# A change to a kernel

A Trainium2 kernel in raw Bass. Each change is traced through the code before it is run; then its result is given, and at the end why.

## The inputs

The reference program's inputs, by name, type and shape:

~~~text
x: float32 [3125, 64]
src: int32 [100000]
dst: int32 [100000]
edge_weight: float32 [100000]
L1_gnn_W_self: float32 [64, 64]
L1_gnn_b_self: float32 [64]
L1_gnn_W_neigh: float32 [64, 64]
L1_gnn_b_neigh: float32 [64]
L2_gnn_Wxz: float32 [3, 64, 64]
L2_gnn_bxz: float32 [64]
L2_gnn_Whz: float32 [3, 64, 64]
L2_gnn_bhz: float32 [64]
L2_gnn_Wxr: float32 [3, 64, 64]
L2_gnn_bxr: float32 [64]
L2_gnn_Whr: float32 [3, 64, 64]
L2_gnn_bhr: float32 [64]
L2_gnn_Wxh: float32 [3, 64, 64]
L2_gnn_bxh: float32 [64]
L2_gnn_Whh: float32 [3, 64, 64]
L2_gnn_bhh: float32 [64]
L3_gnn_qTrans: float32 [64, 64]
L3_gnn_kTrans: float32 [64, 64]
L3_gnn_vTrans: float32 [64, 64]
~~~

## The kernel

This version passes the check below. Parts that the changes do not touch are left out, as marked.

~~~python
import math
from contextlib import ExitStack
import concourse.bass as bass
from concourse import mybir
P = 128
N = 3125
D = 64
E = 100000
HEADS = 4
HD = D // HEADS
T = -(-N // P)
NR = T * P
LAST = N - (T - 1) * P
G = 10
GE = G * P
NG = -(-E // GE)
ECP = NG * G
EDGE_TILES = -(-E // P)
WHOLE_TILES = E // P
REST = E - WHOLE_TILES * P
CHUNK_TILES = -(-ECP // P)
TAIL = 2
OWN_AT = [sum(G - i for i in range(j)) * P for j in range(G + 1)]
CELLS = NR * NR
TILE_CELLS = NR * P
ZEROED_AHEAD = 2
LOAD_EVERY = 2
LOADS_FROM = T - ZEROED_AHEAD
assert NG % 2 and LOADS_FROM + LOAD_EVERY * (T - 1) <= NG
PAD = NR - 1
BANK = 512
CHUNKS = [(c, min(BANK, NR - c)) for c in range(0, NR, BANK)]
PAIRS = T // 2
NPROP = 6
PIECE = 5
# ... lines 36 to 63 left out
def place_rows(eng, k, parts_dram, side, n, placed):
    cols = slice(CHUNKS[n][0], sum(CHUNKS[n]))
    for i, part in enumerate((QPART, KPART)[side]):
        eng.dma_start(rows_of(k)[side][i * HD:(i + 1) * HD, :, cols],
                      parts_dram[part, side, :, :, cols].rearrange("h d n -> d h n")).then_inc(placed[n], 16)
def gnn_layers(nc, x, src, dst, edge_weight, W_self, b_self, W_neigh, b_neigh,
               Wxz, bxz, bhz, Wxh, bxh, bhh, qTrans, kTrans, vTrans, out):
    with ExitStack() as ctx:
        def sb(name, shape, dt, c=ctx):
            return c.enter_context(nc.sbuf_tensor(name, shape, dt))
        table = nc.dram_tensor("table", [CELLS + GE, 2], F32, kind="Internal").ap()
        weights_dram = nc.dram_tensor("weights_dram", [NR * NR], F32, kind="Internal").ap()
        counts_dram = nc.dram_tensor("counts_dram", [NR * NR], F32, kind="Internal").ap()
# ... lines 77 to 93 left out
        parts_dram = nc.dram_tensor("parts_dram", [3, 2, HEADS, HD, NR], BF16, kind="Internal").ap()
        rows_stored, q_placed, k_placed = [[ctx.enter_context(nc.semaphore(f"{name}{n}")) for n in range(len(CHUNKS))]
                                           for name in ("rows_stored", "q_placed", "k_placed")]
        with ExitStack() as c:
            tables_and_products(nc, c, k, sb, table, weights_dram, counts_dram, x, src, dst, edge_weight,
# ... lines 99 to 102 left out
def tiles_of(n):
    c0, w = CHUNKS[n]
    return slice(c0 // P, (c0 + w) // P)
# ... lines 106 to 125 left out
def tables_and_products(nc, c, k, sb, table, weights_dram, counts_dram, x_in, src, dst, edge_weight,
                        W_self, b_self, W_neigh, b_neigh, Wxz, bxz, bhz, Wxh, bxh, bhh, qTrans, kTrans, vTrans,
                        parts_dram, rows_stored, q_placed, k_placed):
    def sem(name):
        return c.enter_context(nc.semaphore(name))
# ... lines 131 to 136 left out
    ZEROS = 2 * NR // 4
# ... lines 138 to 141 left out
    keys, dst_row, dst_tile, w_e = [take([P, ECP], F32) for _ in range(4)]
    parts = take([P, ECP, 6], BF16)
# ... lines 144 to 150 left out
    cells = k["held"][:, 0:2 * NR].rearrange("p (s c two) -> p s c two", c=P, two=2)
    w_whole = k["held"][:, 2 * NR:3 * NR].rearrange("p (q f) -> p q f", q=PIECES)
    w_runs = w_whole[:, :, 0:PIECE * P]
    w_rows = w_runs.rearrange("p q (s c) -> p q s c", c=P)
    zeros = acc[:].rearrange("p t f -> p (t f)")
    take = carver(k["held"][:, 3 * NR:4 * NR])
# ... lines 157 to 165 left out
    tiles_iota, partition = take([P, T], F32), take([P, 1], F32)
# ... lines 167 to 176 left out
    term = sb("term", [P, 4, 2 * D], F32, c)
    halves_sum = sb("halves_sum", [P, D], F32, c)
    gates = (acc, h)
    centred = term[:, :, D:2 * D]
    rest = term[:].rearrange("p t f -> p (t f)")
    squares = c_both[:, 0].rearrange("p q f -> p (q f)")[:, 0:T * D].rearrange("p (t f) -> p t f", f=D)
    piece = [4, PIECE, P]
    ring = ring_area[:].rearrange("p (q j s c) -> p q j s c", q=PIECES, s=PIECE, c=P)
    held = k["held"][:].rearrange("p (q j s c) -> p q j s c", q=PIECES, s=PIECE, c=P)
    kept = kept_area[:].rearrange("p (q j s c) -> p q j s c", q=4, s=PIECE, c=P)
    second = c_both[:, 1].rearrange("p q f -> p (q f)")
    spare = second[:, 0:math.prod(piece)]
    resident = [[held[:, q] for q in range(PIECES)],
                [kept[:, q] for q in range(4)] + [spare.rearrange("p (j s c) -> p j s c", s=PIECE, c=P)]]
    h_t = second[0:D + 1, math.prod(piece):math.prod(piece) + BANK]
    last = c_rows[:, 0]
    row_parts = xs[:, 0].rearrange("p t f -> p (t f)")[:, 0:3 * BANK].bitcast(BF16).rearrange(
        "p (b n c) -> p b n c", b=2, n=3)
    clipped, scale = sb("deg_clipped", [P, 2, T], F32, c), sb("scale", [P, 7, T], F32, c)
    DINV, DIS, NDIS, INV, ROOT, TWICE, CHEB = range(7)
    banks = c.enter_context(nc.psum_tensor("banks", [P, 8, BANK], F32))
    key_row = [banks[:, 3 * b:3 * b + 3].rearrange("p a c -> p (a c)")[:, 0:GE] for b in range(2)]
    numbers = banks[:, 5, GE - 2 * BANK:]
    totals, turned = banks[:, 6:8], banks[:, 3:5]
    in_degrees = slice(8 * G, 8 * G + T)
    own_mask, all_mask = masks[:, 0:GE], masks[:, P:P + GE]
    row_numbers, tile_numbers = numbers[:, 0:P], numbers[:, P:P + T]
    NEAR, WIDE, TURN, SIDES = banks[:, 2], banks[:, 4], banks[0:D, 6], (banks[:, 7], banks[:, 3])
    PROJECTED, VALUES = (banks[:, 2], banks[:, 5]), (banks[:, 7], banks[:, 3])
    NC = len(CHUNKS)
    SMOOTH, SAGE, CHEB1, CHEB2 = (0, 1, 2), 3, 4, 5
    pads_set, edges_landed = sem("pads_set"), sem("edges_landed")
    weights_landed = sem("weights_landed")
    zeros_ready, dummies_zeroed, tiles_zeroed = sem("zeros_ready"), sem("dummies_zeroed"), sem("tiles_zeroed")
    quarter_zeroed = sem("quarter_zeroed")
    small_cleared, small_landed = sem("small_cleared"), sem("small_landed")
    dve_step, pool_step, turned_copied = sem("dve_step"), sem("pool_step"), sem("turned_copied")
    keys_ready = sem("keys_ready")
    raw_ready, edges_turned, edges_read = sem("raw_ready"), sem("edges_turned"), sem("edges_read")
# ... lines 216 to 222 stand in the diff
    later_added, last_found = sem("later_added"), sem("last_found")
    cells_ready, carry_step, carry_ready = sem("cells_ready"), sem("carry_step"), sem("carry_ready")
    body_landed, tail_landed = sem("body_landed"), sem("tail_landed")
    groups_landed, slots_free = sem("groups_landed"), sem("slots_free")
    scratch_read, counts_kept = sem("scratch_read"), sem("counts_kept")
    kept_out_stored, tail_stored, deg_summed = sem("kept_out_stored"), sem("tail_stored"), sem("deg_summed")
    turned_ready = sem("turned_ready")
    half_landed = [sem(f"half_landed{f}") for f in range(2)]
    cells_landed, w_split, c_split = sem("cells_landed"), sem("w_split"), sem("c_split")
    var_ready_a, std_ready_a = sem("var_ready_a"), sem("std_ready_a")
    w_stored, c_stored = sem("w_stored"), [sem(f"c_stored{b}") for b in range(2)]
    FILLED = CHUNK_TILES - 1
    LAST_ROWS = WHOLE_TILES - FILLED * P
    halves = (slice(0, 2 * PIECE), slice(2 * PIECE, T))
    assert {n for n in FIRST_STREAMED} | {KEPT[1], NC - 1} == set(range(NC)) and 4 * (NC - 1) == T - 1
    sums_ready, sums_read = sem("sums_ready"), sem("sums_read")
    post_filled, post_read = sem("post_filled"), sem("post_read")
    side_turned, side_copied = sem("side_turned"), sem("side_copied")
    side_filled, side_read = sem("side_filled"), sem("side_read")
    xs_ready, consts_set, post_step = sem("xs_ready"), sem("consts_set"), sem("post_step")
    var_ready, std_ready = sem("var_ready"), sem("std_ready")
    deg_ready, root_ready = sem("deg_clipped_ready"), sem("deg_root_ready")
    gate_ready, gate_done = sem("gate_ready"), sem("gate_done")
    piece_landed = [sem(f"piece_landed{q}") for q in range(PIECES)]
    piece_used = [sem(f"piece_used{q}") for q in range(PIECES)]
    kept_landed = [[sem(f"kept_landed{r}_{q}") for q in range(PIECES)] for r in range(len(KEPT))]
    last_landed = sem("last_landed")
    h_ready, h_turned, h_copied = sem("h_ready_c"), sem("h_turned_c"), sem("h_copied_c")
    projected, values_made, values_copied = sem("projected"), sem("values_made"), sem("values_copied")
    parts_step, parts_ready = sem("parts_step"), sem("parts_ready")
    def streams(prop):
        return (FIRST_STREAMED, SECOND_STREAMED)[prop] if prop < 2 else STREAMED
    def order_of(prop):
        return SECOND_ORDER if prop == 1 else tuple(range(NC))
    def all_blocks():
        return [(prop, n) for prop in range(NPROP) for n in order_of(prop)]
    def begun(prop, n):
        return 4 * n if prop == 1 and n <= NC - 2 else 0
    def source_order(prop, n):
# ... lines 262 to 273 left out
            return True, late[-1]
        return False, [s for s in source_order(prop, n) if s // PIECE == q][-1]
    def reads_ring(prop, n):
        return n in streams(prop) or (prop, n) == (1, NC - 2)
    loaded, released, counts = {}, {}, [[0, 0] for q in range(PIECES)]
    latest = [None] * PIECES
    for g, (prop, n) in enumerate(all_blocks()):
        if not reads_ring(prop, n):
            continue
        for q in pieces_of(prop, n):
            if n in streams(prop):
                loaded[prop, n, q] = (counts[q][0], latest[q])
                counts[q][0] += 1
            if last_of_piece(prop, n, q) == (False, source_order(prop, n)[-1]):
                latest[q] = (sums_ready, g + 1)
            else:
                counts[q][1] += 1
                released[prop, n, q] = True
                latest[q] = (piece_used[q], counts[q][1])
    def loads_of(n):
        return (1, SAGE) if n == KEPT[0] else (0, SAGE)
    def side_number(prop, n):
        return (prop - SAGE) * NC + n
    def turned_beside(prop, n):
        following = (prop, n + 1) if n + 1 < NC else (prop + 1, 0)
        return following if prop > 1 and following[0] in (SAGE, CHEB1) else None
    def sums_bank(g):
        prop, n = all_blocks()[g]
        return 2 + n if prop == 1 and 1 <= n <= NC - 2 else g % 2
    with nc.Block() as block:
        @block.sync
        def _(sp):
            for tile, dram, landed in ((src_i, src, edges_landed), (dst_i, dst, edges_landed),
                                       (w_raw, edge_weight, weights_landed)):
                sp.dma_start(tile[:, 0:FILLED], dram[0:FILLED * P * P].rearrange("(c t e) -> t c e", t=P, e=P)
                             ).then_inc(landed, 16)
            sp.wait_ge(pads_set, 3)
            for tile, dram, landed in ((src_i, src, edges_landed), (dst_i, dst, edges_landed),
                                       (w_raw, edge_weight, weights_landed)):
                sp.dma_start(tile[0:LAST_ROWS, FILLED],
# ... lines 314 to 319 stand in the diff
                     (self_in[:], W_self), (neigh_in[:, 0], W_neigh), (neigh_in[:, 1], W_neigh),
                     (k["qk"][:, 0:D], qTrans), (k["qk"][:, D:2 * D], kTrans), (k["v"][:], vTrans)]
            for g, w in enumerate((Wxz, Wxh)):
                cols = slice(g * D, (g + 1) * D)
                small += [(k["cheb0"][0:D, cols], w[0]), (cheb2_in[:, cols], w[2])]
                for half in range(2):
                    rows = slice(half * D, (half + 1) * D)
                    small += [(k["cheb1"][rows, cols], w[1]), (k["cheb2"][rows, cols], w[2])]
            for to, frm in small:
                sp.dma_start(to, frm).then_inc(small_landed, 16)
            row = slice(D, D + 1)
            for to, frm in ((k["w_self"][row, :], b_self), (bias_in[row, 0:D], b_neigh),
# ... lines 332 to 337 stand in the diff
            sp.wait_ge(scratch_read, 1)
            for prop in range(NPROP):
                dram = counts_dram if prop < SAGE else weights_dram
                for n in order_of(prop):
                    if prop == 0 and n < NC - 2:
                        tiles_stored(tiles_of(n).stop - 1)
                    if prop == 0 and n == NC - 2:
                        tiles_stored(KEPT_OUT - 1)
                    if n in streams(prop):
                        if prop == 1 and n == 0:
                            sp.wait_ge(kept_out_stored, 16)
                        tiles = 3 if prop == 0 and n == NC - 2 else 4
                        for q in pieces_of(prop, n):
                            free = loaded[prop, n, q][1]
                            if free:
                                sp.wait_ge(free[0], free[1])
                            part = slice(max(begun(prop, n) - q * PIECE, 0), PIECE)
                            sp.dma_start(ring[:, q, 0:tiles, part], piece_of(dram, n, q, tiles)[:, :, part]
                                         ).then_inc(piece_landed[q], 16)
                    elif n in KEPT and prop in loads_of(n):
                        r = KEPT.index(n)
                        if prop == 1:
                            sp.wait_ge(w_split, T + 1)
                            sp.wait_ge(counts_kept, 3)
                            sp.wait_ge(deg_summed, 2)
                            sp.wait_ge(w_stored, 16 * (T + 1))
                            sp.wait_ge(tail_stored, 16)
                        elif prop:
                            sp.wait_ge(sums_ready, NC * (prop - 1) + n + 1)
                        else:
                            sp.wait_ge(xs_ready, NC)
                        for q in range(PIECES):
                            if prop == 0 and q == PIECES - 1:
                                sp.wait_ge(c_stored[1], 16 * PAIRS)
                            sp.dma_start(resident[r][q], piece_of(dram, n, q)).then_inc(kept_landed[r][q], 16)
                    elif n == NC - 1 and prop == SAGE:
                        sp.wait_ge(sums_ready, NC * (prop - 1) + n + 1)
                        sp.dma_start(c_both[:, 0, :, 0:PIECE * P],
                                     by_tile(dram)[T - 1].rearrange("p (q f) -> p q f", q=PIECES)).then_inc(last_landed, 16)
        @block.scalar
        def _(act):
            act.wait_ge(zeros_ready, 1)
            act.wait_ge(edges_landed, 16 * 6)
            blocks = table[0:CELLS].rearrange("(t p c) two -> t p (c two)", p=P, c=NR)
            act.dma_start(table[CELLS:CELLS + GE].rearrange("(p j) two -> p (j two)", p=P),
                          zeros[:, 0:2 * G]).then_inc(dummies_zeroed, 16)
            def zero_tile(t):
                for quarter in range(4):
# ... lines 386 to 395 stand in the diff
                act.wait_ge(group_started, start)
                zero_tile(t)
            act.wait_ge(var_ready_a, 1)
            nc.scalar.activation(stat[:, 2], stat[:, 1], ACT.Sqrt).then_inc(std_ready_a, 1)
            whole = table[0:CELLS].rearrange("(d p f) two -> d p (f two)", d=T, p=P)
            for done in (w_stored, *c_stored):
                act.sem_inc(done, 16)
            def load(t):
                need = act.value_load(load_need[0:1, bass.ds(t, 1)], min_val=1, max_val=NG)
                act.wait_ge(groups_landed, need)
                act.dma_start(cells[:].rearrange("p s c two -> p (s c two)"),
                              whole[bass.ds(t, 1)].rearrange("a p f -> (a p) f")).then_inc(cells_landed, 16)
            def split(t, b, n):
                act.wait_ge(cells_landed, 16 * t + 16)
                act.wait_ge(w_stored, 16 * t + 16)
                act.wait_ge(c_stored[b], 16 * n + 16)
                for s in range(T):
                    ins = nc.scalar.activation(w_rows[:, s // PIECE, s % PIECE], cells[:, s, :, 0], ACT.Copy,
                                               accum_out=deg_parts[:, s, bass.ds(t, 1)])
                ins.then_inc(w_split, 1)
                nc.scalar.copy(c_both[:, b, :, 0:PIECE * P], cells[:, :, :, 1].rearrange("p (q s) c -> p q (s c)", q=PIECES)
                               ).then_inc(c_split, 1)
            def store(t, b, at_need=True):
                if at_need:
                    start = act.value_load(store_need[0:1, bass.ds(t, 1)], min_val=1, max_val=NG)
                    act.wait_ge(groups_landed, start)
                for matrix, tile, done in ((counts_dram, c_both[:, b, :, 0:PIECE * P], c_stored[b]),
                                           (weights_dram, w_runs, w_stored)):
                    act.dma_start(by_tile(matrix)[bass.ds(t, 1)].rearrange("a p (q f) -> (a p) q f", q=PIECES), tile
                                  ).then_inc(done, 16)
            def split_done(t):
                act.wait_ge(w_split, t + 1)
                act.wait_ge(c_split, t + 1)
            load(0)
            split(0, 0, 0)
            def pass_on(q, j):
                t = 4 * q + j
                split_done(t)
                load(t + 1)
# ... lines 435 to 442 left out
            nc.scalar.copy(k["w_neigh"][:], turned[:, 0, 0:D]).then_inc(turned_copied, 1)
            nc.scalar.copy(k["w_self"][0:D, :], turned[0:D, 0, D:2 * D]).then_inc(turned_copied, 1)
# ... lines 445 to 454 left out
            nc.scalar.copy(w_runs, cells[:, :, :, 0].rearrange("p (q s) c -> p q (s c)", q=PIECES)).then_inc(w_split, 1)
# ... lines 456 to 458 left out
            for f, half in enumerate(halves):
                act.dma_start(cells[:, half].rearrange("p s c two -> p (s c two)"),
# ... lines 461 to 467 left out
            for f, half in enumerate(halves):
                act.wait_ge(half_landed[f], 16)
                qs = slice(half.start // PIECE, half.stop // PIECE)
                nc.scalar.copy(w_runs[:, qs], cells[:, half, :, 0].rearrange("p (q s) c -> p q (s c)", s=PIECE)
# ... lines 472 to 487 left out
            def copy_h(n):
# ... lines 489 to 492 left out
                nc.scalar.copy(h_t[0:D, 0:w], TURN[:, 0:w]).then_inc(h_copied, 1)
            def copy_values(n):
                ts = tiles_of(n)
                act.wait_ge(values_made, n + 1)
                nc.scalar.copy(acc[:, ts], VALUES[n % 2][:, 0:CHUNKS[n][1] // P * D].rearrange("p (t f) -> p t f", f=D)
                               ).then_inc(values_copied, 1)
            def copy_turned(prop, n):
# ... lines 500 to 503 left out
                nc.scalar.copy(h_t[0:D, 0:w], TURN[:, 0:w]).then_inc(side_copied, 1)
            for prop in range(1, NPROP):
                for place, n in enumerate(order_of(prop)):
# ... lines 507 to 521 left out
                    nc.scalar.copy(y_t[:, g % 2, 0:w], banks[:, sums_bank(g), 0:w]).then_inc(sums_read, 1)
# ... lines 523 to 532 left out
        def _(dve):
# ... lines 534 to 538 left out
            nc.vector.memset(src_i[:, FILLED], PAD).then_inc(pads_set, 1)
            nc.vector.memset(dst_i[:, FILLED], PAD).then_inc(pads_set, 1)
            nc.vector.memset(w_raw[:, FILLED], 0.0).then_inc(pads_set, 1)
            nc.vector.memset(zeros, 0.0).then_inc(zeros_ready, 1)
            link(nc.vector.memset(ones_f[:], 1.0))
            nc.vector.memset(k["deg_in"][:], 0.0)
            nc.vector.memset(k["x"][:, T - 1, :], 0.0).then_inc(small_cleared, 1)
            nc.vector.memset(ones_bf[:], 1.0).then_inc(small_cleared, 1)
            nc.vector.memset(zero_bf[:], 0.0).then_inc(small_cleared, 1)
            nc.vector.memset(masks[:, P:P + GE], 1.0).then_inc(masks_set, 1)
            nc.vector.memset(parts[:], 0.0).then_inc(parts_cleared, 1)
            dve.wait_ge(edges_landed, 16 * 6)
            link(nc.vector.tensor_scalar(high_i[:], dst_i[:], P.bit_length() - 1, None, ALU.logical_shift_right))
            nc.vector.tensor_scalar(low_i[:], src_i[:], P - 1, None, ALU.bitwise_and)
            link(nc.vector.tensor_tensor(keys_raw[:], src_i[:], dst_i[:], ALU.add))
            link(nc.vector.scalar_tensor_tensor(keys_raw[:], high_i[:], float(TILE_CELLS - P), keys_raw[:],
                                                ALU.mult, ALU.add))
            nc.vector.scalar_tensor_tensor(keys_raw[:], low_i[:], float(NR - 1), keys_raw[:],
                                           ALU.mult, ALU.add).then_inc(keys_ready, 1)
            nc.vector.tensor_copy(high_raw[:], high_i[:]).then_inc(raw_ready, 1)
            link(nc.vector.tensor_scalar(dst_i[:], dst_i[:], P - 1, None, ALU.bitwise_and))
            nc.vector.tensor_copy(low_raw[:], dst_i[:]).then_inc(raw_ready, 1)
            def edges_of(to, banks, n):
                dve.wait_ge(edges_turned, n)
                nc.vector.tensor_copy(to[:], banks[:].rearrange("p a r -> p (a r)")[:, 0:ECP]).then_inc(edges_read, 1)
                dve.wait_ge(edges_read, n)
            edges_of(dst_tile, totals, 1)
            of_groups = dst_tile[:].rearrange("p (g j) -> p g j", j=G)
            nc.vector.tensor_reduce(extremes[:, 0], of_groups, AX.X, ALU.max)
            nc.vector.tensor_reduce(extremes[:, 1], of_groups, AX.X, ALU.min).then_inc(extremes_ready, 1)
            edges_of(keys, turned, 2)
            nc.vector.tensor_copy(keys_now[:].rearrange("p b j -> p (b j)"), keys[:, 0:2 * G]).then_inc(first_keys, 1)
            edges_of(dst_row, totals, 3)
            dve.wait_ge(pool_step, 8)
            nc.vector.tensor_copy(masks[:, 0:P], not_before[:]).then_inc(masks_set, 1)
            nc.vector.tensor_copy(row_numbers, rows_iota[:]).then_inc(masks_set, 1)
            dve.wait_ge(extremes_turned, 1)
            nc.vector.tensor_reduce(group_extremes[:, 0:1], turned[0:NG, 1, 0:P], AX.X, ALU.max)
            link(nc.vector.tensor_reduce(group_extremes[:, 1:2], turned[0:NG, 1, P:2 * P], AX.X, ALU.min))
            nc.vector.tensor_scalar(uses[:, 1], tiles_iota[0:NG, :], group_extremes[:, 0:1], group_less[0:NG, :],
# ... lines 579 to 585 stand in the diff
            nc.vector.tensor_reduce(tile_uses[:, 1:2], turned[0:T, 1, 2 * P:2 * P + NG], AX.X, ALU.min
                                    ).then_inc(extremes_ready, 1)
            nc.vector.tensor_scalar(schedule[:, 0], tiles_iota[0:1, :], float(LOAD_EVERY), float(LOADS_FROM),
                                    ALU.mult, ALU.add)
            nc.vector.tensor_scalar(schedule[:, 1], tiles_iota[0:1, :], float(1 - ZEROED_AHEAD), None, ALU.add)
            link(nc.vector.memset(load_at[:, T:T + 1], float(NG)))
            dve.wait_ge(extremes_turned, 3)
            link(nc.vector.tensor_tensor(load_at[:, 0:T], turned[0:1, 1, 0:T], schedule[:, 0], ALU.max))
            nc.vector.tensor_copy(load_need[:], load_at[:, 0:T]).then_inc(needs_ready, 1)
            nc.vector.tensor_scalar(store_need[:], load_at[:, 1:T + 1], 1.0, float(NG), ALU.add, ALU.min
                                    ).then_inc(needs_ready, 1)
            nc.vector.scalar_tensor_tensor(zero_need[:], turned[0:1, 1, P:P + T], float(NG + 1), schedule[:, 1],
                                           ALU.add, ALU.min).then_inc(needs_ready, 1)
            nc.vector.tensor_copy(tile_numbers, tiles_iota[:]).then_inc(masks_set, 1)
            dve.wait_ge(masks_set, 4)
            def compare_tail(g, b):
                for i in range(TAIL):
                    ins = nc.vector.scalar_tensor_tensor(
                        equal_tail[:, b, i, :], key_row[b], keys[:, bass.ds(g * G - TAIL + i, 1)], all_mask,
                        ALU.is_equal, ALU.mult, accum_out=later_tail[:, b, i:i + 1])
                ins.then_inc(tail_compared, 1)
            def compare_own(g, b, more=True, first=False):
                for j in range(G):
                    ins = nc.vector.scalar_tensor_tensor(
                        equal[b][:, OWN_AT[j]:OWN_AT[j + 1]], key_row[b][:, j * P:GE], keys[:, bass.ds(g * G + j, 1)],
                        own_mask[:, 0:GE - j * P], ALU.is_equal, ALU.mult, accum_out=later[:, b, j:j + 1])
                if more:
                    ins = nc.vector.tensor_copy(keys_now[:, b], keys[:, bass.ds((g + 2) * G, G)])
                ins.then_inc(compared, 1)
# ... lines 615 to 621 stand in the diff
                                        dst_row[:, edges].unsqueeze(2).to_broadcast([P, G, P]), ALU.is_equal)
                nc.vector.tensor_tensor(is_tile[:, b], tile_numbers.unsqueeze(1).to_broadcast([P, G, T]),
                                        dst_tile[:, edges].unsqueeze(2).to_broadcast([P, G, T]), ALU.is_equal
                                        ).then_inc(equal_ready, 1)
            def choose_cells(g, b, slot, final=False):
                dve.wait_ge(slots_free, g + 1)
                at = bass.ds(slot, 1)
                sums_of = amount[:, at].rearrange("p a j two -> p (a j) two")
                dve.wait_ge(totals_ready, g + 1)
                sums = totals[:, b, 0:8 * G].rearrange("p (j c) -> p j c", c=8)[:, :, 0:6]
                nc.vector.tensor_tensor(k["deg_in"][:], k["deg_in"][:], totals[:, b, in_degrees], ALU.add
                                        ).then_inc(degrees_added, 1)
                nc.vector.tensor_reduce(sums_of, sums.rearrange("p j (two n) -> p j two n", n=3), AX.X, ALU.add
                                        ).then_inc(totals_free, 1)
                tail = slice(G - TAIL, G)
                if not final:
                    dve.wait_ge(totals_free, g + 3)
                    nc.vector.scalar_tensor_tensor(
                        carried[:], later[:, b, tail].unsqueeze(2).to_broadcast([P, TAIL, 2]), 1.0,
                        sums_of[:, tail], ALU.is_equal, ALU.mult).then_inc(carry_step, 1)
                    dve.wait_ge(tail_compared, g + 1)
                    dve.wait_ge(carry_step, 5 * g + 1)
                    nc.vector.tensor_tensor(later[:, b, tail], later[:, b, tail], later_tail[:, 1 - b], ALU.add
                                            ).then_inc(later_added, 1)
                    dve.wait_ge(later_added, g + 1)
                nc.vector.scalar_tensor_tensor(last_rel[:], later[:, b], 1.0, keys_rel[:, b], ALU.is_equal, ALU.mult
                                               ).then_inc(last_found, 1)
                dve.wait_ge(last_found, g + 1)
                nc.vector.tensor_tensor(cell[:, at].rearrange("p a j -> p (a j)"), last_rel[:], dummy[:], ALU.add).then_inc(cells_ready, 1)
                if not final:
                    for n in range(3):
                        part = carried_parts[:, :, :, n]
                        ins = nc.vector.tensor_copy(part, carried[:])
                        if n < 2:
                            ins.then_inc(carry_step, 1)
                            dve.wait_ge(carry_step, 5 * g + 2 * n + 2)
                            nc.vector.tensor_tensor(carried[:], carried[:], part, ALU.subtract).then_inc(carry_step, 1)
                            dve.wait_ge(carry_step, 5 * g + 2 * n + 3)
                    ins.then_inc(carry_ready, 1)
            dve.sem_inc(totals_free, 2)
            dve.sem_inc(slots_free, SLOTS)
# ... lines 663 to 694 left out
            row = slice(D, D + 1)
            link(nc.vector.tensor_tensor(k["cheb0"][0:D, :], k["cheb0"][0:D, :], cheb2_in[:], ALU.subtract))
# ... lines 697 to 711 left out
            dve.sem_inc(scratch_read, 1)
# ... lines 713 to 757 left out
            def keep_counts(n):
# ... lines 759 to 765 left out
                for f, half in enumerate(halves):
                    dve.wait_ge(half_landed[f], 16)
                    qs = slice(half.start // PIECE, half.stop // PIECE)
# ... lines 769 to 785 left out
            def split_rows(n):
# ... lines 787 to 791 left out
                for i in range(3):
                    part = row_parts[:, n % 2, i, 0:w]
                    if i == 2:
                        nc.vector.tensor_copy(part, left).then_inc(parts_ready, 1)
                        break
                    nc.vector.tensor_copy(part, left).then_inc(parts_step, 1)
                    dve.wait_ge(parts_step, 4 * n + 2 * i + 1)
                    nc.vector.tensor_tensor(rest[:, 0:w], left, part, ALU.subtract).then_inc(parts_step, 1)
# ... lines 800 to 802 left out
            for prop in range(NPROP):
                for place, n in enumerate(order_of(prop)):
# ... lines 805 to 811 left out
                    if g == 0:
                        dve.wait_ge(tiles_zeroed, T)
# ... lines 814 to 847 left out
                    elif prop == CHEB1:
# ... lines 849 to 855 left out
                        for f, part in enumerate(gates):
                            cols = slice(f * D, f * D + D)
                            ins = nc.vector.tensor_tensor(part[:, ts], side[:, :, cols], term[:, 0:tiles, cols], ALU.add)
                        ins.then_inc(side_read, 1)
                        dve.wait_ge(side_read, m + 1)
                    else:
# ... lines 862 to 864 left out
                        for f, part in enumerate(gates):
                            ins = nc.vector.tensor_tensor(part[:, ts], part[:, ts], term[:, 0:tiles, f * D:f * D + D],
# ... lines 867 to 872 left out
                        dve.sem_inc(h_ready, 1)
# ... lines 874 to 877 left out
        def _(pe):
            pe.wait_ge(pool_step, 2)
            def turn_edges(tile, banks):
                for n in range(CHUNK_TILES):
                    ins = nc.tensor.transpose(banks[:, n // 4, n % 4 * P:(n % 4 + 1) * P], tile[:, n], k["ident"][:])
                ins.then_inc(edges_turned, 1)
            pe.wait_ge(raw_ready, 1)
            turn_edges(high_raw, totals)
# ... lines 886 to 888 left out
            pe.wait_ge(edges_read, 1)
            turn_edges(low_raw, totals)
            pe.wait_ge(edges_read, 2)
# ... lines 892 to 895 left out
            pe.wait_ge(edges_read, 3)
            turn_edges(w_raw, totals)
# ... lines 898 to 910 left out
            pe.wait_ge(edges_read, 4)
            def add_up(g, b, carry=True):
                pe.wait_ge(totals_free, g + 1)
                nc.tensor.matmul(totals[:, b, 0:in_degrees.stop], zero_bf[:], zero_bf[:, 0:in_degrees.stop], start=True, stop=False,
                                 skip_group_check=True)
                pe.wait_ge(equal_ready, g + 1)
                for m in range(G):
                    sums = totals[:, b, 8 * m:8 * m + 6]
# ... lines 919 to 922 left out
                for j in range(G):
                    ins = nc.tensor.matmul(totals[:, b, in_degrees], is_row[:, b, j, :], is_tile[:, b, j, :], start=False,
                                           stop=True, skip_group_check=True)
                if carry:
                    pe.wait_ge(carry_ready, g)
                    for m in range(G):
                        for i in range(TAIL):
                            ins = nc.tensor.matmul(totals[:, b, 8 * m:8 * m + 6], equal_tail[:, b, i, m * P:(m + 1) * P],
                                                   carried_parts[:, i].rearrange("p two n -> p (two n)"), start=False,
# ... lines 932 to 1064 left out
                            if g == 1:
                                pe.wait_ge(consts_set, 1)
                                pe.wait_ge(turned_copied, 2)
                            if g == NC * 2:
                                pe.wait_ge(consts_set, 2)
                            if g:
                                by_nodes(g - 1)
                            if prop in (SAGE, CHEB1):
                                beside(prop, n)
                            if turned_beside(prop, n):
                                turn_h(*turned_beside(prop, n))
                            if prop == CHEB2 and n >= 2:
                                turn_next(n - 2)
                        if prop == CHEB2 and n >= 2 and i == later:
                            project(n - 2)
                    for s in beside_first(n):
                        if prop == 0 and put_off(n, s):
                            ins = second_beside(n, s, rows_for(s))
                            if (prop, n, s // PIECE) in released and last_of_piece(prop, n, s // PIECE) == (True, s):
                                ins.then_inc(piece_used[s // PIECE], 1)
            by_nodes(NC * NPROP - 1)
            for n in (NC - 2, NC - 1):
                turn_next(n)
                project(n)
        @block.gpsimd
        def _(pool):
            pool.wait_ge(dve_step, 1)
            nc.gpsimd.affine_select(out=k["ident"][:], in_=ones_f[:], compare_op=ALU.is_equal, fill=0.0, base=0,
                                    pattern=[[-1, P]], channel_multiplier=1).then_inc(pool_step, 1)
            nc.gpsimd.affine_select(out=not_before[:], in_=ones_f[:], compare_op=ALU.is_ge, fill=0.0, base=0,
                                    pattern=[[1, P]], channel_multiplier=-1).then_inc(pool_step, 1)
            nc.gpsimd.iota(rows_iota[:], pattern=[[1, P]], base=0, channel_multiplier=0,
                           allow_small_or_imprecise_dtypes=True).then_inc(pool_step, 1)
            nc.gpsimd.iota(tiles_iota[:], pattern=[[1, T]], base=0, channel_multiplier=0,
                           allow_small_or_imprecise_dtypes=True).then_inc(pool_step, 1)
            nc.gpsimd.iota(landed_count[:], pattern=[[1, 1]], base=1, channel_multiplier=1,
                           allow_small_or_imprecise_dtypes=True).then_inc(pool_step, 1)
            nc.gpsimd.iota(group_less[:], pattern=[[1, 1]], base=-NG, channel_multiplier=1,
                           allow_small_or_imprecise_dtypes=True).then_inc(pool_step, 1)
            nc.gpsimd.iota(dummy[:], pattern=[[P, G]], base=CELLS, channel_multiplier=1,
# ... lines 1105 to 1121 stand in the diff
                for j in columns:
                    nc.gpsimd.indirect_dma_start(
                        out=table, out_offset=bass.IndirectOffsetOnAxis(ap=cell[:, slot, j:j + 1], axis=0),
                        in_=amount[:, slot, j, :], in_offset=None, compute_op=ALU.add).then_inc(landed, 16)
            BODY = G - TAIL
            def begin(g):
                pool.wait_ge(cells_ready, g + 1)
                pool.sem_inc(group_started, 1)
                need = pool.value_load(zeroed_need[0:1, bass.ds(g, 1)], min_val=1, max_val=T)
                pool.wait_ge(tiles_zeroed, need)
            def previous_landed(g):
                pool.wait_ge(tail_landed, 16 * TAIL * g)
                pool.sem_inc(groups_landed, 1)
                pool.sem_inc(slots_free, 1)
            def group(g, slot):
                begin(g)
                pool.wait_ge(body_landed, 16 * BODY * g)
                pool.sem_inc(group_taken, 1)
                scatter(slot, range(TAIL), body_landed)
                previous_landed(g)
                scatter(slot, range(TAIL, BODY), body_landed)
                scatter(slot, range(BODY, G), tail_landed)
            begin(0)
            pool.sem_inc(group_taken, 1)
            scatter(SLOTS - 1, range(BODY), body_landed)
            scatter(SLOTS - 1, range(BODY, G), tail_landed)
            with pool.Fori(0, ROUNDS) as o:
                for slot in range(SLOTS):
                    group(SLOTS * o + 1 + slot, slot)
            for g in range(SLOTS * ROUNDS + 1, NG - 1):
                group(g, (g - 1) % SLOTS)
            rest = EDGE_TILES - (NG - 1) * G
            begin(NG - 1)
            pool.wait_ge(body_landed, 16 * BODY * (NG - 1))
            pool.sem_inc(group_taken, 1)
            scatter((NG - 2) % SLOTS, range(rest), body_landed)
            previous_landed(NG - 1)
            pool.wait_ge(body_landed, 16 * (BODY * (NG - 1) + rest))
            pool.sem_inc(groups_landed, 1)
            pool.wait_ge(sums_ready, NC * CHEB2 + KEPT[0] + 1)
            for n, (c0, w) in enumerate(CHUNKS):
                cols = slice(c0, c0 + w)
                pool.wait_ge(parts_ready, n + 1)
                pool.dma_start(parts_dram[:, :, :, :, cols].rearrange("i w h d n -> (w h d) i n"), row_parts[:, n % 2, :, 0:w]
# ... lines 1166 to 1171 left out
def attention_layer(nc, c, k, sb, counts_dram, parts_dram, rows_stored, q_placed, k_placed, out):
    def sem(name):
        return c.enter_context(nc.semaphore(name))
# ... lines 1175 to 1181 left out
    o_t = sb("o_t", [P, NR], F32, c)
    den = sb("den", [P, T, HEADS], F32, c)
    zero_row = sb("zero_row_d", [1, BANK], BF16, c)
    banks = c.enter_context(nc.psum_tensor("banks_d", [P, 8, BANK], F32))
# ... lines 1186 to 1199 left out
    out_parts = (slice(0, 4 * (T // 8)), slice(4 * (T // 8), T))
# ... lines 1201 to 1213 left out
    pairs = (slice(0, 2), slice(2, 4))
    LOOPED = (T - 2) // RING * RING
    with nc.Block() as block:
        @block.sync
        def _(sp):
            def load(ci, width, t):
                rows = by_tile(counts_dram)[t].rearrange("p (s c) -> p s c", c=P)[:, bass.ds(4 * ci, width)]
                sp.wait_ge(counts_turned, ci * T + t + 1)
                sp.dma_start(count[:, t % RING, 0:width], rows).then_inc(count_landed[t % RING], 16)
            for t in range(T):
                load(0, 4, t)
                n = t - RING + 1
                if AHEAD <= n + AHEAD < len(CHUNKS):
                    sp.wait_ge(rows_stored[n + AHEAD], 16)
                    place_rows(sp, k, parts_dram, 1, n + AHEAD, k_placed)
                n = t - RING - 1
                if 1 <= n < len(CHUNKS):
                    place_rows(sp, k, parts_dram, 0, n, q_placed)
            with sp.Fori(1, SC) as ci:
# ... lines 1233 to 1236 left out
            for f, ts in enumerate(out_parts):
                sp.wait_ge(out_ready, f + 1)
                full = slice(ts.start, min(ts.stop, T - 1))
                sp.dma_start(out[full.start * P:full.stop * P].rearrange("(t p) f -> p t f", p=P), tmp[:, full]
                             ).then_inc(out_stored, 16)
            sp.dma_start(out[(T - 1) * P:N], tmp[0:LAST, T - 1]).then_inc(out_stored, 16)
            sp.wait_ge(out_stored, 48)
        @block.scalar
        def _(act):
# ... lines 1246 to 1248 left out
            for f in range(2):
                act.sem_inc(scores_read[f], 1)
            def chunk(ci, width):
                W = columns(width)
                def exps(t, j, n, u):
# ... lines 1254 to 1258 left out
                    nc.scalar.copy(by_head[:, j, :, 0:HD],
# ... lines 1260 to 1264 left out
        def _(dve):
# ... lines 1266 to 1272 left out
            dve.sem_inc(weighted, 2)
            dve.sem_inc(acc_read, 1)
# ... lines 1275 to 1319 left out
        def _(pool):
# ... lines 1321 to 1323 left out
            nc.gpsimd.memset(o_t[:, N_SCORED:NR], 0.0).then_inc(v_cleared, 1)
            pool.wait_ge(v_cleared, 3)
            def chunk(ci, width):
                W = columns(width)
                def clip(t, j, n, u):
                    for f in (1, 0):
                        pool.wait_ge(scores_read[f], u + 2)
                        pool.sem_inc(clipping, 1)
# ... lines 1332 to 1336 left out
        def _(pe):
# ... lines 1338 to 1340 left out
            pe.sem_inc(counts_turned, RING)
            pe.sem_inc(values_added, RING)
# ... lines 1343 to 1388 left out
            def chunk(ci, width, next_width, first=False):
# ... lines 1390 to 1399 left out
                pe.sem_inc(acc_full, 1)
# ... lines 1401 to 1430 left out
~~~

## The check

Each version is built for the chip and then run in the instruction-level simulator with its race detector on. The run must end, and the outputs must be finite and agree with the reference within bounds. A version can fail by a data race, a semaphore race, a deadlock, NaN or inf, wrong values, a read of memory that it has not written, or a refusal by the build. The simulator fills memory that was never written with NaN and refuses most reads of bytes that still belong to an earlier tile. The race detector takes semaphore waits and drains, with what follows from them, as order. Queue order serves between TensorE's matmuls and transposes, except in the row-tile case below; on another engine it does not order a compute instruction's write after an earlier compute instruction's read, whatever the distance. It also counts as data races, when nothing orders them, two engines on one PSUM bank and 32-partition quadrant, reads included; two matmuls from different row tiles of one tiling mode into one bank and quadrant; and two Pool instructions in which different Q7 cores both read or both write the same 16 partitions, the cores being counted from each operand's start partition. A wait on an engine's compute instruction covers its earlier compute instructions. Most reads of SBUF or PSUM bytes last written under another tensor's name are refused, padding included.

## Change 1, to the kernel above

~~~diff
--- before.py
+++ after.py
@@ -216,7 +216,9 @@
     extremes_ready, extremes_turned = sem("extremes_ready"), sem("extremes_turned")
     needs_ready, group_started, group_taken = sem("needs_ready"), sem("group_started"), sem("group_taken")
     row_ready, first_keys = sem("row_ready"), sem("first_keys")
-    parts_cleared, weights_parted = sem("parts_cleared"), sem("weights_parted")
+    parts_cleared, ones_parted = sem("parts_cleared"), sem("ones_parted")
+    weights_cast, weights_left = sem("weights_cast"), sem("weights_left")
+    first_zeroed = sem("first_zeroed")
     masks_set, compared, tail_compared = sem("masks_set"), sem("compared"), sem("tail_compared")
     equal_ready, degrees_added = sem("equal_ready"), sem("degrees_added")
     totals_ready, totals_free = sem("totals_ready"), sem("totals_free")
@@ -314,6 +316,12 @@
                              dram[FILLED * P * P:WHOLE_TILES * P].rearrange("(t e) -> t e", e=P)).then_inc(landed, 16)
                 sp.dma_start(tile[LAST_ROWS:LAST_ROWS + 1, FILLED, 0:REST],
                              dram[WHOLE_TILES * P:E].rearrange("(a e) -> a e", a=1)).then_inc(landed, 16)
+            sp.wait_ge(zeros_ready, 1)
+            for t in range(ZEROED_AHEAD):
+                for quarter in range(4):
+                    cols = slice(quarter * ZEROS, (quarter + 1) * ZEROS)
+                    sp.dma_start(table[0:CELLS].rearrange("(t p c) two -> t p (c two)", p=P, c=NR)[t, :, cols], zeros
+                                 ).then_inc(first_zeroed, 16)
             sp.wait_ge(small_cleared, 3)
             small = [(k["x"][:, 0:T - 1, :], x_in[0:(T - 1) * P].rearrange("(t p) f -> p t f", p=P)),
                      (k["x"][0:LAST, T - 1, :], x_in[(T - 1) * P:N]),
@@ -332,6 +340,8 @@
                             (k["cheb0"][row, 0:D], bxz), (bias_in[row, D:2 * D], bhz),
                             (k["cheb0"][row, D:2 * D], bxh), (bias_in[row, 2 * D:3 * D], bhh)):
                 sp.dma_start(to, frm.rearrange("(a f) -> a f", a=1)).then_inc(small_landed, 16)
+            sp.wait_ge(first_zeroed, 64 * ZEROED_AHEAD)
+            sp.sem_inc(tiles_zeroed, ZEROED_AHEAD)
             def tiles_stored(last_tile):
                 for t in (last_tile - 1, last_tile):
                     sp.wait_ge(c_stored[t % 2], 16 * (t // 2 + 2))
@@ -386,10 +396,18 @@
                     cols = slice(quarter * ZEROS, (quarter + 1) * ZEROS)
                     act.dma_start(blocks[bass.ds(t, 1), :, cols].rearrange("a p c -> (a p) c"), zeros
                                   ).then_inc(quarter_zeroed, 16)
-                act.wait_ge(quarter_zeroed, 64 * t + 64)
+                act.wait_ge(quarter_zeroed, 64 * t - 64 * (ZEROED_AHEAD - 1))
                 act.sem_inc(tiles_zeroed, 1)
-            for t in range(ZEROED_AHEAD):
-                zero_tile(t)
+            act.wait_ge(edges_turned, 4)
+            turned_weights = totals.rearrange("p a r -> p (a r)")[:, 0:ECP]
+            nc.scalar.copy(w_e[:], turned_weights).then_inc(weights_cast, 1)
+            act.wait_ge(parts_cleared, 1)
+            nc.scalar.copy(parts[:, :, 0], turned_weights).then_inc(weights_cast, 1)
+            act.wait_ge(weights_cast, 2)
+            act.sem_inc(edges_read, 1)
+            for n in range(1, 3):
+                act.wait_ge(weights_left, n)
+                nc.scalar.copy(parts[:, :, n], w_e[:]).then_inc(weights_cast, 1)
             act.wait_ge(needs_ready, 4)
             with act.Fori(ZEROED_AHEAD, T) as t:
                 start = act.value_load(zero_need[0:1, bass.ds(t, 1)], min_val=1, max_val=T)
@@ -579,7 +597,6 @@
                                     ALU.is_le, ALU.mult)
             nc.vector.tensor_scalar(uses[:, 0], tiles_iota[0:NG, :], group_extremes[:, 1:2], landed_count[0:NG, :],
                                     ALU.is_ge, ALU.mult).then_inc(extremes_ready, 1)
-            edges_of(w_e, totals, 4)
             dve.wait_ge(extremes_turned, 2)
             nc.vector.tensor_scalar(zeroed_need[:], turned[0:1, 1, 0:NG], 1.0, None, ALU.add).then_inc(needs_ready, 1)
             nc.vector.tensor_reduce(tile_uses[:, 0:1], turned[0:T, 1, P:P + NG], AX.X, ALU.max)
@@ -615,7 +632,8 @@
                 dve.wait_ge(row_ready, g + 2 if more else NG)
                 edges = bass.ds(g * G, G)
                 if first:
-                    dve.wait_ge(weights_parted, 7)
+                    dve.wait_ge(ones_parted, 2)
+                    dve.wait_ge(weights_cast, 4)
                 nc.vector.tensor_copy(parts_g[:, b], parts[:, edges, :])
                 nc.vector.tensor_tensor(keys_rel[:, b], keys[:, edges], dummy[:], ALU.subtract)
                 nc.vector.tensor_tensor(is_row[:, b], row_numbers.unsqueeze(1).to_broadcast([P, G, P]),
@@ -1105,17 +1123,14 @@
                            allow_small_or_imprecise_dtypes=True).then_inc(pool_step, 1)
             nc.gpsimd.iota(partition[:], pattern=[[0, 1]], base=0, channel_multiplier=1,
                            allow_small_or_imprecise_dtypes=True).then_inc(pool_step, 1)
-            def part(ins, n):
-                ins.then_inc(weights_parted, 1)
-                pool.wait_ge(weights_parted, n)
             pool.wait_ge(parts_cleared, 1)
-            part(nc.gpsimd.memset(parts[:, 0:WHOLE_TILES, 3:4], 1.0), 1)
-            part(nc.gpsimd.tensor_scalar(parts[:, WHOLE_TILES, 3:4], partition[:], float(REST), None, ALU.is_lt), 2)
-            pool.wait_ge(edges_read, 4)
-            for n in range(3):
-                part(nc.gpsimd.tensor_copy(parts[:, :, n], w_e[:]), 2 * n + 3)
-                if n < 2:
-                    part(nc.gpsimd.tensor_tensor(w_e[:], w_e[:], parts[:, :, n], ALU.subtract), 2 * n + 4)
+            nc.gpsimd.memset(parts[:, 0:WHOLE_TILES, 3:4], 1.0).then_inc(ones_parted, 1)
+            pool.wait_ge(ones_parted, 1)
+            nc.gpsimd.tensor_scalar(parts[:, WHOLE_TILES, 3:4], partition[:], float(REST), None, ALU.is_lt
+                                    ).then_inc(ones_parted, 1)
+            for n in range(2):
+                pool.wait_ge(weights_cast, n + 2)
+                nc.gpsimd.tensor_tensor(w_e[:], w_e[:], parts[:, :, n], ALU.subtract).then_inc(weights_left, 1)
             pool.wait_ge(needs_ready, 4)
             pool.wait_ge(dummies_zeroed, 16)
             def scatter(slot, columns, landed):
~~~

### Trace

1. The diff, in order.
- Semaphores: `weights_parted` goes. `ones_parted`, `weights_cast`, `weights_left` and `first_zeroed` come.
- SP: eight DMAs of `zeros` into table tiles 0 and 1, counted on `first_zeroed`.
- SP, after the small loads: a wait for `64 * ZEROED_AHEAD`, then `sp.sem_inc(tiles_zeroed, ZEROED_AHEAD)`.
- ACT: the two leading `zero_tile` calls go and the count in `zero_tile` shifts. ACT now copies PSUM banks 6 and 7 into `w_e` and `parts[:, :, 0]`, gives the fourth `edges_read`, and casts parts 1 and 2.
- DVE: `edges_of(w_e, totals, 4)` goes. The first group waits on `ones_parted` and `weights_cast`.
- Pool: the casts go; the ones, the last-tile mask and two subtractions stay.

2. Constants: T = 25, NR = 3200, NG = 79, ECP = 790, WHOLE_TILES = 781, REST = 32. `ZEROS = 2 * NR // 4` = 1600, and `zeros` is `acc` as T*D = 25*64 = 1600 columns. Each SP DMA therefore moves [128, 1600] to [128, 1600]; four quarters fill 6400 columns. SP waits `zeros_ready` first, so the source is written. Eight DMAs give 128, and `64 * ZEROED_AHEAD` is 128. Only the full count is awaited.

3. Does the shifted ACT count fit? At t = 2 ACT has issued one tile, 64; the wait is 128 - 64 = 64. At t = 12 it has issued eleven, 704; the wait is 768 - 64 = 704. At t = 24 it has issued 23, 1472; the wait is 1536 - 64 = 1472. The total on `tiles_zeroed` is 2 + 23 = 25, which meets DVE's `dve.wait_ge(tiles_zeroed, T)`, so DVE cannot overwrite `acc` there before the zero DMAs end.

4. The weight chain. ACT waits `edges_turned` 4, the last transpose of `w_raw`. It copies to `w_e` (cast 1), waits `parts_cleared`, copies to `parts[:, :, 0]` (cast 2), waits 2 and raises `edges_read`. Pool waits 2, subtracts part 0 in place and raises `weights_left` to 1. ACT waits 1 and writes part 1 (cast 3). Pool waits 3 and subtracts; left is 2. ACT writes part 2 (cast 4). DVE waits 4 and `ones_parted` 2 before `parts_g`. Every write to `w_e` follows the earlier read through a semaphore.

5. Can the fourth `edges_read` be confused with DVE's three? PE runs `pe.wait_ge(edges_read, 3)` before `turn_edges(w_raw, totals)`, and ACT increments only after that transpose. The increments are ordered. ACT's reads of banks 6 and 7 end before PE passes `pe.wait_ge(edges_read, 4)` and `add_up` writes there. DVE's read of those banks ended at count 3. No bank conflict is visible.

6. Operands: ScalarE may read PSUM, and a 790-column fp32 read spans two banks, which the Trainium skill permits for trn2. The Pool instructions touch SBUF only and start at partition 0, so cores keep their own partitions. The memset of column 3 covers tiles 0 to 780 and the mask tile 781; ACT touches columns 0 to 2. `parts` was cleared by DVE before both.

7. Does ACT's new place cause a cycle? ACT needs `edges_turned` 4, which needs DVE's first three evacuations. Those precede any printed DVE wait on ACT. PE's wait for `edges_read` 4 comes after the transposes. Pool's `needs_ready` wait needs DVE, which no longer stops for the weights there. No cycle appears.

8. The remaining change is who raises `tiles_zeroed`. Before, ACT made every increment, in tile order, so value n meant tiles 0 to n-1. Now SP adds 2 and ACT adds 1 per later tile. Question: is SP's increment ordered before ACT's first?
ACT's first loop trip waits `group_started` for `zero_need[2]`. `schedule[:, 1]` is t + 1 - 2 = t - 1, so the minimum gives at most 1 and the load has min_val 1: start is 1. Pool's `begin(0)` does `pool.sem_inc(group_started, 1)` before `pool.wait_ge(tiles_zeroed, need)`. ACT's tile 2 is therefore released without any wait on SP's 2.

9. Another path from SP to ACT is sought. `begin(0)` follows `cells_ready`, which follows `choose_cells`, PE's `add_up`, the weight casts and the keys. SP's part in these is the edge and weight loads, issued before the zeroing. `first_zeroed` is awaited by SP alone, and SP raises `tiles_zeroed` after all small loads are issued. No printed line on the way to `group_started` 1 waits for `small_landed`; parts of the PE and DVE streams there are left out (898 to 910, 663 to 694).

10. Does a wait exist that either increment meets? `zeroed_need` is a group's highest tile plus one. If group 0 holds only tile 0, need is 1: SP's 2 meets it, and so does ACT's 1 for tile 2. In the second case Pool scatters adds into tile 0 while SP's zero DMAs may be in flight. If the edges come in random dst order, nearly every need is 25, which only the whole sum meets, and nothing is ambiguous. The schedule, with loads from group 23 and tiles released one per group, makes sense for edges ordered by dst, about three groups to a tile; then early needs are 1 or 2. The printed lines do not show the data.

11. Weighing: the cast chain, PSUM hand-over and counts close. The one open place is `tiles_zeroed`, raised by SP and ACT with no order between SP's 2 and ACT's first 1, while Pool waits for small values. With dst-ordered edges the forecast is a semaphore race reported at Pool's wait, ahead of any data race on the table. A pass remains possible if the data demands all 25 tiles at once or an unseen wait orders the two.

Verdict before the run: it fails with a semaphore race (chance of passing: 36 in 100).

### Result

The version failed with a semaphore race.

~~~text
SemaphoreRace: Activation (I-436) increments semaphore 126:tiles_zeroed from 2 to 3 and is not ordered after Pool (I-7478)'s wait for it >= 1, which can be met by SP (I-99) (incremented it to 2) and also by this update: on hardware the wait may pass after either.
~~~

## Trying a fix

Step 8 found it: Pool's I-7478 in `begin` waits for 1; SP's I-99 raises `tiles_zeroed` to 2, Activation's I-436 to 3, unordered. Let Activation await `first_zeroed` and make every increment itself, since an SP wait alone does not order Activation's loop.

~~~diff
--- before.py
+++ after.py
@@ -341,6 +341,4 @@
                             (k["cheb0"][row, D:2 * D], bxh), (bias_in[row, 2 * D:3 * D], bhh)):
                 sp.dma_start(to, frm.rearrange("(a f) -> a f", a=1)).then_inc(small_landed, 16)
-            sp.wait_ge(first_zeroed, 64 * ZEROED_AHEAD)
-            sp.sem_inc(tiles_zeroed, ZEROED_AHEAD)
             def tiles_stored(last_tile):
                 for t in (last_tile - 1, last_tile):
@@ -409,4 +407,6 @@
                 act.wait_ge(weights_left, n)
                 nc.scalar.copy(parts[:, :, n], w_e[:]).then_inc(weights_cast, 1)
+            act.wait_ge(first_zeroed, 64 * ZEROED_AHEAD)
+            act.sem_inc(tiles_zeroed, ZEROED_AHEAD)
             act.wait_ge(needs_ready, 4)
             with act.Fori(ZEROED_AHEAD, T) as t:
~~~

All increments of `tiles_zeroed` now come from ACT in program order, the 2 only after all 128 counts of `first_zeroed`; later ones follow it, and the total stays 2 + 23 = 25. SP's DMAs need only `zeros_ready` and earlier DVE steps, so ACT's new wait closes no cycle. The remaining risk is a second fault in the cast chain or in left-out lines, hidden by this message. The traced counts there close, so a pass is likely. Chance of passing: 87 in 100.

The patched version passed the check.

The run confirms that the patch cures the fault: `tiles_zeroed` counts a prefix of the tiles again. It was not run on a chip. "make every increment itself" is stronger than needed: SP could keep its increment if ACT's first came after it. SP keeps the eight DMAs but no longer raises the count, and zeroing tile 2 on ACT can no longer overlap them.

## Why change 1 failed

The rule comes from how the checker treats a wait for at least a count: an increment it did not count is safe when ordered after the wait, or after the increments that it counted. Before the change ACT alone raised `tiles_zeroed`, in tile order through `zero_tile`, so queue order protected every small wait.

By the code a chip could be harmed: Pool might add into tile 0 while its zeros are still being written. Whether timing would ever allow it is not run.

The trace in hindsight. The forecast was right. Step 8 decided it, and step 10 named the harm, the scatter into tile 0. Step 9 rested on left-out lines of PE and DVE; the message shows that no wait there orders the pair. Step 10 guessed at edges ordered by dst; the wait for >= 1 in the message shows that a small value is possible as the checker sees it. Step 11's doubt about an unseen wait is settled. The patched version passes in the simulator with the cast chain and PSUM hand-over of steps 4 to 6 unchanged.

To carry over. When part of the work behind a counting semaphore moves to another engine, look at each wait for a value below the total. An increment that could also meet the wait, in place of those that it counts, must be ordered after that wait, or after the increments that it does count. Otherwise either engine's increment may meet the wait, and the count no longer names a prefix of the work.
